# A change to a kernel

A Trainium2 kernel in raw Bass. Each change is traced through the code before it is run; then its result is given, and at the end why.

## The inputs

From the reference program:

~~~python
kernel_name = 'mk_early_fusion_d2_tok_img768_r4_f1f5f2'
~~~

The reference program's inputs, by name, type and shape:

~~~text
x: float32 [16, 3, 96, 96]
txt: float32 [16, 512, 192]
L0_tok_ln_w: float32 [3, 96, 96]
L0_tok_ln_b: float32 [3, 96, 96]
L0_tok_conv_w: float32 [3, 3, 1, 1]
L0_tok_conv_b: float32 [3]
L0_tok_proj_w: float32 [192, 768]
L0_tok_proj_b: float32 [192]
L0_tok_pos_emb: float32 [1, 36, 192]
L0_attn_W_qkv: float32 [192, 576]
L0_attn_W_proj: float32 [192, 192]
L0_attn_b_proj: float32 [192]
L0_attn_proj_mat: float32 [44, 16]
L0_ffn_Wqk: float32 [192, 384]
L0_ffn_bqk: float32 [384]
L0_ffn_Wv: float32 [3, 192, 64]
L0_ffn_bv: float32 [3, 64]
L0_ffn_conv_w: float32 [64, 1, 3]
L0_ffn_conv_b: float32 [64]
L0_ffn_glob: float32 [4, 64]
L0_ffn_pos_bias: float32 [64, 64]
L0_ffn_Wg1: float32 [192, 32]
L0_ffn_bg1: float32 [32]
L0_ffn_Wg2: float32 [32, 3]
L0_ffn_bg2: float32 [3]
L0_ffn_Wp: float32 [192, 192]
L0_ffn_bp: float32 [192]
L1_attn_wq: float32 [192, 192]
L1_attn_bq: float32 [192]
L1_attn_wk: float32 [192, 192]
L1_attn_bk: float32 [192]
L1_attn_wv: float32 [192, 192]
L1_attn_bv: float32 [192]
L1_attn_wo: float32 [192, 192]
L1_attn_bo: float32 [192]
L1_attn_th1_w: float32 [12, 12]
L1_attn_th1_b: float32 [12]
L1_attn_th2_w: float32 [12, 12]
L1_attn_th2_b: float32 [12]
L1_ffn_Ws: float32 [192, 9]
L1_ffn_bs: float32 [9]
L1_ffn_W1: float32 [9, 192, 768]
L1_ffn_b1: float32 [9, 768]
L1_ffn_W2: float32 [9, 768, 192]
L1_ffn_b2: float32 [9, 192]
~~~

## The kernel

This version passes the check below. Parts that the changes do not touch are left out, as marked.

~~~python
from contextlib import ExitStack
import concourse.bass as bass
from concourse import mybir
from concourse.alu_op_type import AluOpType as ALU
ACT = mybir.ActivationFunctionType
AX = mybir.AxisListType
F32, I32, U32 = mybir.dt.float32, mybir.dt.int32, mybir.dt.uint32
B = 16
IMG, PATCH, CH = 96, 16, 3
SIDE = IMG // PATCH
NPATCH = SIDE * SIDE
PIX = CH * PATCH * PATCH
NTXT = 512
N = NPATCH + NTXT
R = 110
T = 5
NP = R * T
LAST = N - R * (T - 1)
D = 192
C = 96
KC = D // C
H = 12
HD = D // H
M = 44
# ... lines 25 to 28 left out
E1 = 9
FF = 768
FC = FF // 128
SL = 128
SLOT_TILES = (B * N + E1 * (SL - 1)) // SL
# ... lines 34 to 40 left out
QH = QT // 2
HQ = H * QH
# ... lines 43 to 54 left out
class Signal:
    def __init__(self, nc, name, per, primed=False):
        self.sem, self.per, self.first = nc.alloc_semaphore(name), per, int(primed)
# ... lines 58 to 64 left out
class Count:
    def __init__(self, nc, name, first=0):
        self.sem, self.first = nc.alloc_semaphore(name), first
# ... lines 68 to 88 left out
def setup(k, A):
    nc = k.nc
    k.wide = nc.alloc_sbuf_tensor("X", [128, B * T, D], F32)
    k.X = k.wide[0:R]
# ... lines 93 to 95 left out
    k.passed = nc.alloc_semaphore("passed")
    k.PS = nc.alloc_psum_tensor("PS", [128, 8, 512], F32)
def patch_tokens(k, A):
    nc, X, PS = k.nc, k.X, k.PS
# ... lines 100 to 103 left out
    with ExitStack() as ctx:
# ... lines 105 to 127 left out
        def sem(name):
            return nc.alloc_semaphore("tk_" + name)
        proj_in, w_in, ln_in, text_in = sem("proj_in"), sem("w_in"), sem("ln_in"), sem("text_in")
        img_in = [sem(f"img_in{j}") for j in range(G3)]
        zeroed, empty, filled, made = sem("zeroed"), sem("empty"), sem("filled"), sem("made")
        step, offset, biased, posted = sem("step"), sem("offset"), sem("biased"), sem("posted")
# ... lines 134 to 136 left out
        with nc.Block() as block:
# ... lines 138 to 156 left out
            def _(sp):
                sp.dma_start(cw[:], row(A["L0_tok_conv_w"].rearrange("o c y x -> (o c y x)"))
                             .broadcast_to([128, CH * CH])).then_inc(proj_in, 16)
                sp.dma_start(projT[:], A["tok_proj_wT"].rearrange("(q p) n -> p q n", p=128)).then_inc(proj_in, 16)
                sp.dma_start(cb[:], row(A["L0_tok_conv_b"]).broadcast_to([128, CH])).then_inc(w_in, 16)
                sp.dma_start(pb[:], row(A["L0_tok_proj_b"]).broadcast_to([W3, D])).then_inc(w_in, 16)
                for j in range(G3):
                    s = slice(j * NPATCH, (j + 1) * NPATCH)
                    sp.dma_start(posb[s], A["L0_tok_pos_emb"][0]).then_inc(w_in, 16)
                for j in range(G3):
                    s = slice(j * NPATCH, (j + 1) * NPATCH)
                    sp.dma_start(lnw[s], A["tok_ln_w_patches"]).then_inc(ln_in, 16)
                    sp.dma_start(lnb[s], A["tok_ln_b_patches"]).then_inc(ln_in, 16)
                for b in range(B):
                    g, j = b // G3, b % G3
                    sp.wait_ge(added, g + 1)
                    sp.dma_start(X[0:NPATCH, b * T, :], y[j * NPATCH:(j + 1) * NPATCH, g, :]).then_inc(placed, 16)
                sp.wait_ge(placed, 16 * B)
            @block.scalar
            def _(act):
# ... lines 177 to 198 left out
            def _(pool):
                pool.memset(mean_of[:], 1.0 / NPATCH).then_inc(filled, 1)
                pool.memset(k.ident[:], 0.0).then_inc(filled, 1)
                pool.memset(k.causal[:], 0.0).then_inc(filled, 1)
                pool.memset(k.mhalf[:], -0.5)
                pool.wait_ge(filled, 1)
                pool.affine_select(out=mean_of[:], in_=mean_of[:], compare_op=ALU.is_ge, fill=0.0, base=0,
                                   pattern=[[-NPATCH, G3], [0, NPATCH]], channel_multiplier=1).then_inc(filled, 1)
                pool.wait_ge(filled, 4)
                pool.affine_select(out=mean_of[:], in_=mean_of[:], compare_op=ALU.is_ge, fill=0.0, base=NPATCH - 1,
                                   pattern=[[NPATCH, G3], [0, NPATCH]], channel_multiplier=-1).then_inc(made, 1)
                pool.affine_select(out=k.ident[:], in_=k.ident[:], compare_op=ALU.not_equal, fill=1.0,
                                   base=0, pattern=[[-1, 128]], channel_multiplier=1).then_inc(made, 1)
                pool.affine_select(out=k.causal[:], in_=k.causal[:], compare_op=ALU.is_ge, fill=NEG,
                                   base=0, pattern=[[-1, R]], channel_multiplier=1)
                pool.wait_ge(varied, 1)
                pool.tensor_tensor(rstd[:], var[:], k.mhalf[0:W3, 0:NG3], ALU.pow).then_inc(powed, 1)
            @block.vector
            def _(dve):
# ... lines 218 to 272 left out
            def _(pe):
# ... lines 274 to 277 left out
                pe.wait_ge(made, 2)
# ... lines 279 to 293 left out
class Norm:
# ... lines 295 to 311 left out
    def dve(self, dve, b):
        k = self.k
        step = Chain(dve, self.dv, b)
# ... lines 315 to 326 left out
        for t in range(T):
            dve.tensor_scalar(self.xn[:, t, :], k.X[:, b * T + t, :], self.mv[:, t, 0:1], self.rstd[:, t:t + 1],
                              ALU.subtract, ALU.mult).then_inc(self.xn_ready.sem, 1)
# ... lines 330 to 333 left out
        PS, ident = self.k.PS, self.k.ident
# ... lines 335 to 342 left out
        PS, W = self.k.PS, (T - 1) * R
# ... lines 344 to 351 left out
def performer(k, A):
    nc, X, PS, ident = k.nc, k.X, k.PS, k.ident
    EPS, HC, PAIRS = 1e-4, H // KC, H // 2
    HALF = 0.125 ** 0.5
    NT = B * T
# ... lines 357 to 359 left out
    PW, HV = 2 * M + 1, HD + 1
# ... lines 361 to 371 left out
    with ExitStack() as ctx:
# ... lines 373 to 375 left out
        w_in, z, tr, cp, ml, mc = (nc.alloc_semaphore("pf_" + n) for n in ("w_in", "z", "tr", "cp", "ml", "mc"))
        NW = 16 * (1 + 4 + 2 + HC)
        pieces = A["L0_attn_W_qkv"].rearrange("(c p) n -> p c n", p=PC)
        with nc.Block() as block:
            @block.sync
            def _(sp):
                sp.dma_start(wqk[:], chunked(A["L0_attn_W_qkv"])[:, :, 0:2 * D]).then_inc(w_in, 16)
                sp.wait_ge(z, 1)
                for h in range(HC):
                    sp.dma_start(feat[h * HD:(h + 1) * HD, h * M:(h + 1) * M], A["attn_proj_matT"]).then_inc(w_in, 16)
                for a in range(2):
                    sp.dma_start(wK[a * PC:(a + 1) * PC, :, HM:HM + D], pieces[:, :, (1 + a) * D:(2 + a) * D]).then_inc(w_in, 16)
                    sp.dma_start(wQ[a * PC:(a + 1) * PC, :, HM:HM + C], pieces[:, :, a * C:(a + 1) * C]).then_inc(w_in, 16)
                sp.dma_start(wp[0:C], chunked(A["L0_attn_W_proj"])).then_inc(w_in, 16)
                sp.dma_start(wp[C:C + 1, KC - 1, :], row(A["L0_attn_b_proj"])).then_inc(w_in, 16)
                sp.wait_ge(w_in, NW)
            @block.gpsimd
            def _(pool):
                pool.memset(own[:], 1.0).then_inc(mc, 1)
                pool.memset(epsrow[:], 0.0).then_inc(mc, 1)
                pool.memset(eps[:], EPS)
                pool.wait_ge(mc, 2)
                pool.affine_select(out=own[:, 0:1], in_=own[:, 0:1], compare_op=ALU.is_gt, fill=0.0, base=M,
                                   pattern=[[0, 1]], channel_multiplier=-1).then_inc(mc, 1)
                pool.affine_select(out=own[:, 1:2], in_=own[:, 1:2], compare_op=ALU.is_ge, fill=0.0, base=-M,
                                   pattern=[[0, 1]], channel_multiplier=1).then_inc(mc, 1)
                pool.affine_select(out=epsrow[:], in_=epsrow[:], compare_op=ALU.not_equal, fill=EPS, base=-2 * M,
                                   pattern=[[0, 2 * M]], channel_multiplier=1)
            @block.vector
            def _(dve):
                dve.memset(feat[:], 0.0).then_inc(z, 1)
                dve.wait_ge(mc, 4)
                dve.tensor_copy(own34[:].rearrange("p (a d) -> p a d", d=HV), own[:].unsqueeze(2).broadcast_to([2 * M, 2, HV]))
                for q in range(2):
                    dve.wait_ge(tr, q + 1)
                    for a in range(2):
                        ins = dve.tensor_copy(wT[:, q, :, :, a * PC:(a + 1) * PC].rearrange("p a c n -> p (a c) n"),
                                              PS[0:C, q, 0:KC * D].rearrange("p (x n) -> p x n", n=PC))
                    ins.then_inc(cp, 1)
                for q in range(2):
                    w, sign = ((wQ, 0.5), (wK, -0.5))[q]
                    for a in range(2):
                        dve.wait_ge(ml, 2 * q + a + 1)
                        rows_a = slice(a * PC, (a + 1) * PC)
                        dve.tensor_scalar(w[rows_a, :, 0:HM], PS[rows_a, 2 + 3 * a:5 + 3 * a, 0:HM], sign, None, ALU.mult) \
                           .then_inc(cp, 1)
            @block.tensor
            def _(pe):
                pe.wait_ge(w_in, NW)
                for q in range(2):
                    for c in range(KC):
                        for ci in range(KC):
                            ins = pe.transpose(PS[0:C, q, c * D + ci * C:c * D + (ci + 1) * C],
                                               wqk[:, ci, q * D + c * C:q * D + (c + 1) * C], ident[0:C, 0:C])
                    ins.then_inc(tr, 1)
                for q in range(2):
                    pe.wait_ge(cp, q + 1)
                    for a in range(2):
                        if q:
                            pe.wait_ge(cp, 3 + a)
                        for c in range(NC):
                            ins = pe.matmul(PS[:, 2 + 3 * a + c, 0:HM],
                                            wT[:, q, a, c, :], feat[:],
                                            start=True, stop=True)
                        ins.then_inc(ml, 1)
    spill = nc.dram_tensor("pf_spill", (B, PC, NC * NP), F32, kind="Internal").ap()
    with ExitStack() as ctx:
# ... lines 443 to 460 left out
        raw = sb("raw", [PW, 2, PAIRS, VW])
# ... lines 462 to 471 left out
        def sem(name):
            return nc.alloc_semaphore("pf_" + name)
# ... lines 474 to 496 left out
        with nc.Block() as block:
            @block.sync
            def _(sp):
# ... lines 500 to 519 left out
            def _(pool):
                pool.memset(low[:], 3.0e38).then_inc(filled, 1)
                pool.memset(e[:, :, :, 2 * M:PW], 1.0).then_inc(filled, 1)
                pool.wait_ge(filled, 2)
                pool.memset(v1[:, :, :, W34:VW], 1.0).then_inc(filled, 1)
                pool.wait_ge(filled, 3)
                pool.memset(oT[C:C + 1, :, :, :], 1.0).then_inc(filled, 1)
                for b in range(B + 2):
                    if b < B:
                        pool.wait_ge(var, b + 1)
                        pool.tensor_tensor(rstd[:, b, :], ve[:, b, :], k.mhalf[0:R, 0:T], ALU.pow).then_inc(powed, 1)
                    if b >= 2:
                        pool.wait_ge(topped, b - 1)
                        pool.partition_all_reduce(stab[:, b - 2:b - 1], top[:, b - 2:b - 1], 128, bass.bass_isa.ReduceOp.max) \
                            .then_inc(stabbed, 1)
            @block.vector
            def _(dve):
# ... lines 537 to 547 left out
                def norm(u):
                    if u < NT:
# ... lines 550 to 553 left out
                        dve.tensor_scalar(xn[:, u % 4], X[:, u, :].rearrange("p (c n) -> p c n", c=NC).unsqueeze(2)
                                          .broadcast_to([R, NC, 2, PC]), mv[:, u, 0:1], rstd[:, u // T, u % T:u % T + 1],
                                          ALU.subtract, ALU.mult).then_inc(xn_in, 1)
# ... lines 557 to 583 left out
                for s in range(KSTEPS):
# ... lines 585 to 603 left out
                    for b in images_at(s, 4):
                        dve.wait_ge(kmax, T * (b + 1))
                        dve.tensor_reduce(top[:, b:b + 1], low[:, T * b:T * b + T], AX.X, ALU.min).then_inc(lowest, 1)
                        dve.wait_ge(lowest, b + 1)
                        dve.tensor_scalar(top[:, b:b + 1], top[:, b:b + 1], -1.0, None, ALU.mult).then_inc(topped, 1)
                    for b in images_at(s - 1, T - 1 + LAG):
                        dve.wait_ge(rawc, b + 1)
                        dve.tensor_tensor(kvo[:, b], raw[0:2 * M, b % 2, :, 0:W34],
                                          own34[:].unsqueeze(1).broadcast_to([2 * M, PAIRS, W34]), ALU.mult).then_inc(kvown, 1)
                    for b in images_at(s - 2, T - 1 + LAG):
                        dve.wait_ge(vsum, b + 1)
                        dve.tensor_tensor(vso[:, b], PS[0:2 * M, VB + b % 2, 0:PAIRS * W34].rearrange("p (j x) -> p j x", x=W34),
                                          own34[:].unsqueeze(1).broadcast_to([2 * M, PAIRS, W34]), ALU.mult).then_inc(vsown, 1)
                dve.wait_ge(stabbed, B)
                dve.tensor_reduce(gmax[:], stab[:], AX.X, ALU.max).then_inc(gm, 1)
                dve.wait_ge(gm, 1)
                dve.tensor_scalar(scale[:], stab[:], gmax[:], None, ALU.subtract).then_inc(gsub, 1)
                def heads(a):
                    return a.rearrange("p (h m) -> p h m", m=M)
                def features(u):
# ... lines 624 to 626 left out
                    dve.tensor_reduce(mq[:, u % 2, :].rearrange("p (a h) -> p a h", a=2), dash, AX.X, ALU.max).then_inc(qmax, 1)
# ... lines 628 to 635 left out
                    dve.tensor_tensor(f[:, u % 4, :].rearrange("p (a h m) -> p a h m", a=2, m=M), dash,
                                      dq[:, u % 2, :].rearrange("p (a h) -> p a h", a=2).unsqueeze(3)
                                      .broadcast_to([R, 2, HC, M]), ALU.subtract).then_inc(qsub, 1)
                def divide(u):
                    if 0 <= u < NT:
# ... lines 641 to 646 left out
                        dve.tensor_tensor(o[:, u % 2, :].rearrange("p (h d) -> p h d", d=HD), on[:, :, 0:HD],
                                          zq[:, u % 2, :].unsqueeze(2).broadcast_to([R, H, HD]), ALU.mult).then_inc(o_in, 1)
# ... lines 649 to 670 left out
            def _(act):
# ... lines 672 to 758 left out
            def _(pe):
# ... lines 760 to 870 left out
def gated_attention(k, A):
    nc, X, PS, ident = k.nc, k.X, k.PS, k.ident
    SCALE = HD0 ** -0.5
    HALF = NP // 2
    PAIRS, KINDS = B // 2, 3
    STEP = T * KINDS
    NS = PAIRS * STEP
# ... lines 878 to 880 left out
    with ExitStack() as ctx:
# ... lines 882 to 891 left out
        w_in = nc.alloc_semaphore("ga_w_in")
# ... lines 893 to 923 left out
        def sem(name):
            return nc.alloc_semaphore("ga_" + name)
# ... lines 926 to 941 left out
        def span(n):
            p, t, kind = place(n)
# ... lines 944 to 967 left out
        number = {}
# ... lines 969 to 990 left out
        with nc.Block() as block:
            @block.sync
            def _(sp):
                for src, n, dst in GROUPS:
                    sp.dma_start(wqk[0:C, :, dst:dst + n], chunked(A["L0_ffn_Wqk"])[:, :, src:src + n]).then_inc(w_in, 16)
                    sp.dma_start(wqk[C:C + 1, KC - 1, dst:dst + n], row(A["L0_ffn_bqk"])[:, src:src + n]).then_inc(w_in, 16)
                for e in range(E0):
                    sp.dma_start(wv[0:C, :, e * HD0:(e + 1) * HD0], chunked(A["L0_ffn_Wv"][e])).then_inc(w_in, 16)
                    sp.dma_start(wv[C:C + 1, KC - 1, e * HD0:(e + 1) * HD0], row(A["L0_ffn_bv"][e])).then_inc(w_in, 16)
                sp.dma_start(wg1[0:C], chunked(A["L0_ffn_Wg1"])).then_inc(w_in, 16)
                sp.dma_start(wg1[C:C + 1, KC - 1, :], row(A["L0_ffn_bg1"])).then_inc(w_in, 16)
                sp.dma_start(wg2[0:HID], A["L0_ffn_Wg2"]).then_inc(w_in, 16)
                sp.dma_start(wg2[HID:HID + 1], row(A["L0_ffn_bg2"])).then_inc(w_in, 16)
                sp.dma_start(wpa[:], A["L0_ffn_Wp"][0:2 * HD0]).then_inc(w_in, 16)
                sp.dma_start(wpb[0:HD0], A["L0_ffn_Wp"][2 * HD0:D]).then_inc(w_in, 16)
                sp.dma_start(wpb[HD0:HD0 + 1], row(A["L0_ffn_bp"])).then_inc(w_in, 16)
                sp.dma_start(cw[:], A["L0_ffn_conv_w"].rearrange("d a w -> d (a w)")).then_inc(w_in, 16)
                sp.dma_start(cb[:], A["L0_ffn_conv_b"].rearrange("(d a) -> d a", a=1)).then_inc(w_in, 16)
                sp.wait_ge(w_in, NW)
            @block.gpsimd
            def _(pool):
# ... lines 1012 to 1016 left out
                def convolve(p, i, part):
# ... lines 1018 to 1021 left out
                    if part == 0:
# ... lines 1023 to 1029 left out
                        pool.tensor_scalar(side[:, 0], src[:, 0:N], cw[:, 0:1], None, ALU.mult).then_inc(convd, 1)
# ... lines 1031 to 1051 left out
                for n in range(FIRST, END):
                    s = n % STEP
                    if 0 <= n < NS:
                        p, t, kind = place(n)
# ... lines 1056 to 1067 left out
            def _(dve):
# ... lines 1069 to 1080 left out
                def norm(p, j):
                    if p < PAIRS and j < 2 * T:
# ... lines 1083 to 1089 left out
                        dve.tensor_scalar(xn[:, m % 4, :], X[:, b * T + t, :], mv[:, b, t, 0:1], rstd[:, p, b % 2, t:t + 1],
                                          ALU.subtract, ALU.mult).then_inc(xn_in, 1)
                def take(n, piece):
                    kind, i, j = piece
# ... lines 1094 to 1104 left out
                    if kind == "L":
                        dve.wait_ge(given[m % 2], m // 2 + 1)
                        lg = PS[0:R, bank, 0:2 * T * E0].rearrange("p (t e) -> p t e", e=E0)
                        base = 15 * p
                        dve.tensor_reduce(gm[:], lg, AX.X, ALU.max).then_inc(gate, 1)
                        dve.wait_ge(gate, base + 1)
                        dve.tensor_tensor(gd[:], lg, wide(gm), ALU.subtract).then_inc(taken[m % 2], 1)
                def wide(a):
                    return a[:].unsqueeze(2).broadcast_to([R, 2 * T, E0])
                def gates_first(p):
                    if p >= PAIRS:
                        return
                    base = 15 * p
                    def done(ins, at):
                        ins.then_inc(gate, 1)
                        dve.wait_ge(gate, base + at)
# ... lines 1121 to 1129 left out
                def gates_last(p):
                    if p >= PAIRS:
                        return
                    base = 15 * p
                    def done(ins, at):
                        ins.then_inc(gate, 1)
                        dve.wait_ge(gate, base + at)
# ... lines 1137 to 1160 left out
                for n in range(FIRST, END):
                    s, p = n % STEP, n // STEP
                    if 0 <= n < NS:
# ... lines 1164 to 1169 left out
                        for u in range(2):
                            dve.tensor_reduce(nmx[:, n % 4, u:u + 1], scores(n, u), AX.X, ALU.max, negate=True).then_inc(peaked, 1)
                    m = n - TAKE
                    if 0 <= m < NS:
                        _, t, kind = place(m)
                        dve.wait_ge(pv, m + 1)
                        if m >= 2 * KINDS:
                            dve.wait_ge(given[number[m // KINDS * KINDS - KINDS - 1 + OUT, "out"] % 2],
                                        number[m // KINDS * KINDS - KINDS - 1 + OUT, "out"] // 2 + 1)
                        if kind < 2:
                            dve.tensor_copy(c01[:, kind, m // KINDS % 2, :], PS[:, VB, 0:R]).then_inc(comb, 1)
# ... lines 1181 to 1199 left out
                    if 0 <= n < NS:
                        _, t, kind = place(n)
# ... lines 1202 to 1207 left out
                    if m is not None:
                        mp, t, _ = place(m)
# ... lines 1210 to 1215 left out
            def _(act):
                def take(n, piece):
                    kind, i, j = piece
# ... lines 1219 to 1286 left out
            def _(pe):
# ... lines 1288 to 1291 left out
                def give(n, piece):
                    kind, i, j = piece
# ... lines 1294 to 1346 left out
                def produce(m, i):
                    p, t, _ = place(m)
# ... lines 1349 to 1354 left out
                def score_pair(n):
                    p, t, kind = place(n)
# ... lines 1357 to 1386 left out
                def values(m):
                    p, t, kind = place(m)
# ... lines 1389 to 1426 left out
def talking_heads(k, A, logits, tokens, turned, wz, bz):
    nc, X, PS, ident = k.nc, k.X, k.PS, k.ident
    HALF, HK = NP // 2, N // 2
    NT = B * NTILE
# ... lines 1431 to 1447 left out
    with ExitStack() as ctx:
# ... lines 1449 to 1451 left out
        w_in, z, cp, blank = (nc.alloc_semaphore("th_" + n) for n in ("w_in", "z", "cp", "blank"))
        NW = 16 * (2 * NC + 4 + 6 * H + 5 + 1 + 2 + 2)
        with nc.Block() as block:
            @block.sync
            def _(sp):
                for c in range(NC):
                    sp.dma_start(wq[0:C, :, c, :], chunked(A["attn1_wqT"])[:, :, c * PC:(c + 1) * PC]).then_inc(w_in, 16)
                    sp.dma_start(wq[C:C + 1, KC - 1, c, :], row(A["L1_attn_bq"])[:, c * PC:(c + 1) * PC]).then_inc(w_in, 16)
                for w, n in ((wk, "k"), (wv, "v")):
                    sp.dma_start(w[0:C], chunked(A[f"attn1_w{n}T"])).then_inc(w_in, 16)
                    sp.dma_start(w[C:C + 1, KC - 1, :], row(A["L1_attn_b" + n])).then_inc(w_in, 16)
                sp.dma_start(ws[0:C], chunked(A["L1_ffn_Ws"])).then_inc(w_in, 16)
                sp.dma_start(ws[C:C + 1, KC - 1, :], row(A["L1_ffn_bs"])).then_inc(w_in, 16)
                sp.wait_ge(w_in, NW)
            @block.scalar
            def _(act):
                for h in range(H):
                    for a in range(2):
                        p = a * PC + h % 4 * HD
                        act.dma_start(th1[p:p + HD, h // 4, :], A["attn1_th1_wT"][h:h + 1].broadcast_to([HD, H])) \
                           .then_inc(w_in, 16)
                act.wait_ge(blank, 3)
                for h in range(H):
                    for s in range(2):
                        p = s * 64 + h * QH
                        act.dma_start(th2[p:p + QH, :], A["attn1_th2_wT"][h:h + 1].broadcast_to([QH, H])).then_inc(w_in, 16)
                        act.dma_start(b1[p:p + QH, :], row(A["L1_attn_th1_b"])[:, h:h + 1].broadcast_to([QH, 1])).then_inc(w_in, 16)
                for h in range(H - 4, H):
                    act.dma_start(wo[h % 4 * 32:h % 4 * 32 + HD, 1, :], A["attn1_woT"][h * HD:(h + 1) * HD, :]).then_inc(w_in, 16)
                act.dma_start(wo[:, 0, :], A["attn1_woT"][0:128, :]).then_inc(w_in, 16)
                for s in range(2):
                    act.dma_start(th2[s * 64 + HQ:s * 64 + HQ + 1, :], row(A["L1_attn_th2_b"])).then_inc(w_in, 16)
                act.dma_start(wo[HD:HD + 1, 1, :], row(A["L1_attn_bo"])).then_inc(w_in, 16)
                act.wait_ge(w_in, NW)
            @block.gpsimd
            def _(pool):
# ... lines 1488 to 1493 left out
                pool.affine_select(out=d3[:, 0:H, :], in_=d3[:, 0:H, :], compare_op=ALU.not_equal, fill=1.0, base=0,
                                   pattern=[[-QH, H], [-1, QH]], channel_multiplier=1).then_inc(z, 1)
                pool.affine_select(out=one[:, 1:2], in_=one[:, 1:2], compare_op=ALU.not_equal, fill=1.0, base=-HD,
                                   pattern=[[0, 1]], channel_multiplier=1).then_inc(z, 1)
                pool.wait_ge(z, 4)
                pool.affine_select(out=d3[:, 0:H, :], in_=d3[:, 0:H, :], compare_op=ALU.not_equal, fill=1.0, base=-64,
                                   pattern=[[-QH, H], [-1, QH]], channel_multiplier=1).then_inc(z, 1)
                pool.wait_ge(z, 5)
                for s in range(2):
                    pool.affine_select(out=d3[:, H, :], in_=d3[:, H, :], compare_op=ALU.not_equal, fill=float(N),
                                       base=-(64 * s + HQ), pattern=[[0, QH]], channel_multiplier=1).then_inc(z, 1)
                    pool.wait_ge(z, 6 + s)
            @block.vector
            def _(dve):
                dve.wait_ge(w_in, NW)
                dve.wait_ge(z, 7)
                dve.tensor_reduce(d2[:], d3[:].rearrange("p h n -> p n h"), AX.X, ALU.add).then_inc(cp, 1)
                dve.tensor_scalar(th1[:], th1[:], HD ** -0.5, None, ALU.mult).then_inc(cp, 1)
                dve.wait_ge(cp, 2)
                dve.tensor_tensor(mix[:], th2[:].unsqueeze(2).broadcast_to([MR, H, QH]),
                                  d2[:].unsqueeze(1).broadcast_to([MR, H, QH]), ALU.mult).then_inc(cp, 1)
    with ExitStack() as ctx:
# ... lines 1516 to 1535 left out
        def sem(name):
            return nc.alloc_semaphore("th_" + name)
# ... lines 1538 to 1580 left out
        with nc.Block() as block:
            @block.sync
            def _(sp):
# ... lines 1584 to 1588 left out
                for n0, n in ((0, R), (R, SL - R)):
                    sp.dma_start(tokens[B * N + n0:B * N + n0 + n], v[0:n, 1].rearrange("p t h d -> p (t h d)")[:, 0:2 * D]).then_inc(cleared, 16)
# ... lines 1591 to 1603 left out
            def _(pool):
# ... lines 1605 to 1629 left out
            def _(dve):
# ... lines 1631 to 1709 left out
                for b, i, n in STEPS:
# ... lines 1711 to 1732 left out
                    if before and is_tile(n - 1) and before[1] in ENDS:
# ... lines 1734 to 1739 left out
                        dve.tensor_tensor(oT[:, :, g * GQ:g * GQ + nq], PS[:, bank, 0:2 * nq].rearrange("p (g n) -> p g n", g=2),
                                          one[:].unsqueeze(2).broadcast_to([128, 2, nq]), ALU.add).then_inc(summed, 1)
# ... lines 1742 to 1747 left out
            def _(act):
# ... lines 1749 to 1810 left out
            def _(pe):
# ... lines 1812 to 1906 left out
                                                    start=t == 0 and hg != 1, stop=t == T - 1 and hg != 0)
                        ins.then_inc(pv, 1)
    outer.close()
def experts(k, A, out):
    nc, X, PS, ident = k.nc, k.X, k.PS, k.ident
# ... lines 1912 to 1918 stand in the diff
            return ctx.enter_context(nc.sbuf_tensor("ex_" + name, shape, dt))
        logits = sb("logits", [R, NT, E1])
        wz = sb("wz", [128, NC, FF])
        bz = sb("bz", [128, FC])
        phase(k, talking_heads, A, logits, tokens, turned, wz, bz)
# ... lines 1924 to 1928 left out
        expert_of = sb("expert_of", [1, SLOT_TILES], I32)
        token_of = sb("token_of", [SL, SLOT_TILES], U32)
        weight_of = sb("weight_of", [SL, SLOT_TILES])
# ... lines 1932 to 1934 left out
        cx = sb("cx", [SL, AHEAD, NC, 2 * PC])
        cxT = sb("cxT", [128, 2, NC, SL])
        cb = sb("cb", [128, 2, FC])
        cy = sb("cy", [SL, 2, D])
        cw = wz[:].rearrange("p c n -> p (c n)").rearrange("p (i c f n) -> p i c f n", i=2, c=NC, n=128)
# ... lines 1940 to 1946 stand in the diff
            x = tmp("x", [128, 2, NC, HALF])
            h = tmp("h", [128, FC, NP])
            ch = h[:].rearrange("p f n -> p (f n)")[:, 0:2 * FC * SL].rearrange("p (i f n) -> p i f n", i=2, n=SL)
            chosen = tmp("chosen", [R, NT, E1])
            e = tmp("e", [R, NT, E1])
            true = tmp("true", [R, T, E1])
            rank = tmp("rank", [R, E1])
            mx = tmp("mx", [R, NT])
            sm = tmp("sm", [R, NT])
            below = tmp("below", [R, R])
            every = tmp("every", [R, R])
            total, earlier, *ahead = (w1[0:R, i].rearrange("p c i n -> p (c i n)")[:, 0:NT * E1]
                                      .rearrange("p (t e) -> p t e", e=E1) for i in range(E1 - 4, E1))
            fill = tmp("fill", [R, JT])
            count = tmp("count", [R, E1])
            tiles = tmp("tiles", [R, E1])
# ... lines 1963 to 1972 stand in the diff
            lane_hot = hot[:, 0:2 * GC * SL].rearrange("p (g i n) -> p g i n", g=2, i=GC)
            tile_hot = hot[:, 2 * GC * SL:2 * GC * (SL + 2 * SLOT_TILES)].rearrange("p (g i v n) -> p g i v n", g=2, i=GC, v=2)
            w_in, w_all = sem("w_in"), sem("w_all")
            x_in = [sem(f"x_in{i}") for i in range(2)]
# ... lines 1977 to 1983 stand in the diff
            FLIP = 11
            LISTS = 6
            LOADS = {4: ((0,), (1,)), 5: ((), (2, 3)), 6: ((5, 6), ()), 7: ((7, 8), ()), 8: ((), (4, 5)), 9: ((), (6, 7)),
                     10: ((), (8,)), 11: ((1, 2), ()), 12: ((3, 4), ())}
            NW = 16 * (3 * E1 - 1)
            with nc.Block() as block:
                @block.sync
                def _(sp):
# ... lines 1992 to 1998 left out
                    sp.dma_start(b1_rows[:], A["L1_ffn_b1"].rearrange("e (f p) -> (e f) p", p=128)).then_inc(rows_in, 16)
                    sp.dma_start(b2[:].rearrange("p e n -> p (e n)"), row(A["L1_ffn_b2"].rearrange("e n -> (e n)"))
                                 .broadcast_to([128, E1 * D])).then_inc(w_in, 16)
                    for b in range(B):
# ... lines 2003 to 2006 left out
                        at = result[b * N:(b + 1) * N]
                        sp.dma_start(at[0:N - LAST].rearrange("(t r) d -> r t d", r=R), X[:, b * T:b * T + T - 1, :]).then_inc(kept, 16)
                        sp.dma_start(at[N - LAST:N], X[0:LAST, b * T + T - 1, :]).then_inc(kept, 16)
                    sp.wait_ge(kept, 32 * B)
                    sp.wait_ge(rows_in, 16)
                    for i in range(2):
                        sp.wait_ge(x_in[i], 16 * B)
                def raise_chosen(act, j):
# ... lines 2015 to 2020 left out
                    for f in range(FC):
                        act.activation(ch[:, j % 2, f, :], PS[:, 2 + 2 * (j % 2) + f // 3, f % 3 * SL:(f % 3 + 1) * SL], ACT.Gelu,
                                       bias=cb[:, j % 2, f:f + 1]).then_inc(cgelu, 1)
                @block.scalar
                def _(act):
                    act.wait_ge(routed, 2)
                    act.activation(e[:], e[:], ACT.Exp).then_inc(exped, 1)
                    for b in range(B):
# ... lines 2029 to 2036 left out
                        if 5 in firsts:
                            act.wait_ge(slotted, 1)
                        if 1 in firsts:
                            act.wait_ge(listed, NG2)
# ... lines 2041 to 2047 left out
                    for j in range(NS):
# ... lines 2049 to 2051 left out
                        act.activation(cxT[:, j % 2].rearrange("p c n -> p (c n)"), PS[:, j % 2, 0:NC * SL], ACT.Copy).then_inc(xcopied, 1)
                        if j:
                            raise_chosen(act, j - 1)
                    raise_chosen(act, NS - 1)
                @block.gpsimd
                def _(pool):
                    pool.iota(rank[:], pattern=[[-1, E1]], base=E1, channel_multiplier=0,
                              allow_small_or_imprecise_dtypes=True).then_inc(masked, 1)
                    pool.memset(true[:], 1.0).then_inc(masked, 1)
                    pool.wait_ge(masked, 2)
                    pool.affine_select(out=true[:, T - 1, :], in_=true[:, T - 1, :], compare_op=ALU.is_ge, fill=0.0,
                                       base=LAST - 1, pattern=[[0, E1]], channel_multiplier=-1).then_inc(masked, 1)
                    pool.memset(below[:], 1.0).then_inc(made, 1)
                    pool.memset(every[:], 1.0).then_inc(made, 1)
                    pool.wait_ge(made, 2)
                    pool.affine_select(out=below[:], in_=below[:], compare_op=ALU.is_ge, fill=0.0, base=-1,
                                       pattern=[[1, R]], channel_multiplier=-1).then_inc(made, 1)
                    pool.iota(fill[:], pattern=[[SL, JT]], base=0, channel_multiplier=0,
# ... lines 2070 to 2081 stand in the diff
                        pool.indirect_dma_start(cx[:, j % AHEAD].rearrange("p c n -> p (c n)"), None, tokens,
                                                bass.IndirectOffsetOnAxis(ap=token_of[:, j:j + 1], axis=0)).then_inc(gathered[j % AHEAD], 16)
                    pool.wait_ge(found, 1)
                    for j in range(AHEAD):
                        pick(j)
                    pool.wait_ge(kept, 32 * B)
                    for j in range(NS):
                        if j + AHEAD < NS:
# ... lines 2090 to 2093 left out
                        pool.indirect_dma_start(result, bass.IndirectOffsetOnAxis(ap=token_of[:, j:j + 1], axis=0), cy[:, j % 2, :], None,
                                                compute_op=ALU.add).then_inc(sent, 16)
                    pool.wait_ge(sent, 16 * NS)
                @block.vector
                def _(dve):
                    n = 0
                    def step(ins):
                        nonlocal n
                        n += 1
                        ins.then_inc(done, 1)
                        dve.wait_ge(done, n)
                    def wide(a):
                        return a[:].unsqueeze(2).broadcast_to([R, NT, E1])
# ... lines 2107 to 2123 left out
                    dve.tensor_reduce(mx[:], logits[:], AX.X, ALU.max).then_inc(routed, 1)
                    dve.wait_ge(routed, 1)
                    dve.tensor_tensor(e[:], logits[:], wide(mx), ALU.subtract).then_inc(routed, 1)
                    dve.wait_ge(exped, 1)
                    step(dve.tensor_reduce(sm[:], e[:], AX.X, ALU.add))
                    step(dve.reciprocal(sm[:], sm[:]))
# ... lines 2130 to 2134 left out
                    step(dve.tensor_tensor(e[:], e[:], wide(prob), ALU.is_equal))
                    dve.wait_ge(masked, 3)
                    step(dve.tensor_tensor(e[:], e[:], rank[:].unsqueeze(1).broadcast_to([R, NT, E1]), ALU.mult))
                    step(dve.tensor_reduce(mx[:], e[:], AX.X, ALU.max))
                    step(dve.tensor_tensor(e[:], e[:], wide(mx), ALU.is_equal))
                    dve.tensor_tensor(chosen[:].rearrange("p (b t) e -> p b t e", t=T), e[:].rearrange("p (b t) e -> p b t e", t=T),
                                      true[:].unsqueeze(1).broadcast_to([R, B, T, E1]), ALU.mult).then_inc(routed, 1)
# ... lines 2142 to 2164 left out
                    full = e[:].rearrange("p t e -> p (t e)")[:, 0:E1 * JT].rearrange("p (e j) -> p e j", j=JT)
                    dve.wait_ge(made, 6)
                    step(dve.tensor_tensor(full, count[:].unsqueeze(2).broadcast_to([R, E1, JT]),
                                           fill[:].unsqueeze(1).broadcast_to([R, E1, JT]), ALU.is_gt))
                    step(dve.tensor_reduce(tiles[:], full, AX.X, ALU.add))
# ... lines 2170 to 2172 left out
                    step(dve.tensor_scalar(start[:], end[:, 0:E1], float(SL), None, ALU.mult))
                    step(dve.tensor_tensor(a[:], a[:], start[:].unsqueeze(1).broadcast_to([R, NT, E1]), ALU.add))
                    add(4)
                    prepare(5)
                    step(dve.tensor_tensor(a[:], a[:], earlier[:], ALU.add))
                    step(dve.tensor_tensor(a[:], a[:], chosen[:], ALU.mult))
                    step(dve.tensor_reduce(mx[:], a[:], AX.X, ALU.add))
                    step(dve.tensor_scalar(sm[:], mx[:], 1.0 / SL, -0.5 + 0.5 / SL, ALU.mult, ALU.add))
# ... lines 2181 to 2190 stand in the diff
                    add(5)
                    def weigh(j):
                        x_of = dve.value_load(expert_of[0:1, j:j + 1], min_val=0, max_val=E1 - 1)
                        if j >= 2:
                            dve.wait_ge(cprod, j - 1)
                            dve.wait_ge(cgelu, FC * (j - 1))
                        dve.tensor_copy(cb[:, j % 2, :], b1[:, x_of, :])
                        dve.tensor_copy(cw[:, j % 2].rearrange("p c f n -> p (c f n)"), w1[:, x_of].rearrange("p c f n -> p (c f n)")) \
                           .then_inc(wcopied, 1)
                    def spread(a, g, n):
# ... lines 2201 to 2207 stand in the diff
                        dve.tensor_tensor(lane_hot[:, g % 2], lane[:].unsqueeze(1).broadcast_to([R, GC, SL]), spread(mx, g, SL), ALU.is_equal)
                        dve.tensor_tensor(tile_hot[:, g % 2, :, 0, :], same, spread(ident_of, g, SLOT_TILES), ALU.mult)
                        dve.tensor_tensor(tile_hot[:, g % 2, :, 1, :], same, spread(prob, g, SLOT_TILES), ALU.mult).then_inc(onehot, 1)
                        dve.wait_ge(onehot, g + 1)
                    dve.wait_ge(slotted, 1)
                    for b in range(6, B):
                        prepare(b)
                        if LISTS <= b < LISTS + NG2 // 2:
                            one_hot(2 * (b - LISTS))
                            one_hot(2 * (b - LISTS) + 1)
                        if b == B - 1:
                            dve.wait_ge(hprod, FC * B)
# ... lines 2220 to 2230 stand in the diff
                            dve.wait_ge(found, 1)
                    for j in range(NS):
                        if j + 2 < NS:
                            weigh(j + 2)
                        x_of = dve.value_load(expert_of[0:1, j:j + 1], min_val=0, max_val=E1 - 1)
# ... lines 2236 to 2242 left out
                def _(pe):
                    for b in range(B):
# ... lines 2245 to 2259 left out
                        if b == FLIP + 1:
                            pe.wait_ge(found, 1)
# ... lines 2262 to 2272 left out
                        if b == 0:
                            pe.wait_ge(routed, 3)
                            pe.wait_ge(made, 3)
# ... lines 2276 to 2281 left out
                        for g in range(2 * (b - LISTS), 2 * (b - LISTS) + 2) if LISTS <= b < LISTS + NG2 // 2 else ():
                            pe.wait_ge(onehot, g + 1)
                            for i in range(GC):
                                u = g * GC + i
                                n = rows(u % T)
                                ins = pe.matmul(PS[:, 7, 0:2 * NS], lane_hot[0:n, g % 2, i, :], tile_hot[0:n, g % 2, i].rearrange("p v n -> p (v n)"),
                                                start=u == 0, stop=u == NT - 1)
# ... lines 2289 to 2295 stand in the diff
                        if j >= 2:
                            pe.wait_ge(xcopied, j - 1)
                        for c in range(NC):
                            ins = pe.transpose(PS[:, j % 2, c * SL:(c + 1) * SL], cx[:, j % AHEAD, c, :], ident[:])
                        ins.then_inc(xturned, 1)
                    def first_product(j):
# ... lines 2302 to 2305 left out
                        for i in range(FC // 2):
                            for c in range(NC):
                                for a in range(2):
                                    s = slice(a * PC, (a + 1) * PC)
                                    ins = pe.matmul(PS[:, 2 + 2 * (j % 2) + a, i * SL:(i + 1) * SL], cw[s, j % 2, c, i, :], cxT[s, j % 2, c, :],
                                                    start=c == 0, stop=c == NC - 1)
                        ins.then_inc(cprod, 1)
                    def second_product(j):
                        x_of = pe.value_load(expert_of[0:1, j:j + 1], min_val=0, max_val=E1 - 1)
# ... lines 2315 to 2323 left out
                    first_product(0)
                    pe.wait_ge(added, T * B)
                    for j in range(NS):
                        if j + 2 < NS:
                            turn_chosen(j + 2)
# ... lines 2329 to 2350 stand in the diff
        @block.sync
        def _(sp):
            dst = out.rearrange("b n d -> n b d")
            for t in range(T):
                sp.dma_start(dst[t * R:t * R + rows(t)], k.X[0:rows(t), t::T, :]).then_inc(stored, 16)
            sp.wait_ge(stored, 16 * T)
def phase(k, run, *args):
    nc = k.nc
    free = set(nc.free_semaphores)
    run(k, *args)
    nc.clear_and_free_semaphores(sorted(free - set(nc.free_semaphores)))
    nc.all_engine_barrier()
# ... lines 2363 to 2410 left out
~~~

## The check

Each version is built for the chip and then run in the instruction-level simulator with its race detector on. The run must end, and the outputs must be finite and agree with the reference within bounds. A version can fail by a data race, a semaphore race, a deadlock, NaN or inf, wrong values, a read of memory that it has not written, or a refusal by the build. The simulator fills memory that was never written with NaN and refuses most reads of bytes that still belong to an earlier tile.

## Change 1, to the kernel above

~~~diff
--- before.py
+++ after.py
@@ -1912,7 +1912,7 @@
     NT, HT, HALF = B * T, B * T // 2, NP // 2
     JT = -(-B * N // SL)
     tokens = nc.dram_tensor("ex_tokens", (B * N + SL, 2 * D), F32, kind="Internal").ap()
-    result = nc.dram_tensor("ex_result", (B * N + SL, D), F32, kind="Internal").ap()
+    result = out.rearrange("b n d -> (b n) d")
     turned = nc.dram_tensor("ex_turned", (B, D, NP), F32, kind="Internal").ap()
     with ExitStack() as ctx:
         def sb(name, shape, dt=F32):
@@ -1940,7 +1940,6 @@
         NS = SLOT_TILES
         def sem(name):
             return nc.alloc_semaphore("ex_" + name)
-        free = set(nc.free_semaphores)
         with ExitStack() as first:
             def tmp(name, shape, dt=F32):
                 return first.enter_context(nc.sbuf_tensor("ez_" + name, shape, dt))
@@ -1963,10 +1962,13 @@
             end = tmp("end", [R, E1 + 1])
             start = tmp("start", [R, E1])
             which = tmp("which", [R, SLOT_TILES])
-            number = tmp("number", [R, SLOT_TILES])
+            number = tmp("number", [SL, SLOT_TILES])
             ident_of = tmp("ident_of", [R, NT])
             lane = tmp("lane", [R, SL])
-            spare = tmp("spare", [SL, 1])
+            last = tmp("last", [SL, SL])
+            raw = tmp("raw", [SL, SLOT_TILES])
+            full = tmp("full", [SL, SLOT_TILES])
+            other = tmp("other", [SL, 1])
             ids = tmp("ids", [SL, SLOT_TILES])
             GC, NG2 = 8, NT // 8
             hot = w1[0:R, 1:5].rearrange("p e c i n -> p (e c i n)")
@@ -1977,7 +1979,7 @@
             hprod, gelu, yprod, biased, added, kept = (sem(n) for n in ("hprod", "gelu", "yprod", "biased", "added", "kept"))
             made, masked, routed, exped, counted, done, slotted = (sem(n) for n in ("made", "masked", "routed", "exped", "counted",
                                                                                     "done", "slotted"))
-            onehot, listed, flipped, found, rows_in = (sem(n) for n in ("onehot", "listed", "flipped", "found", "rows_in"))
+            onehot, listed, copied, flipped, found, rows_in = (sem(n) for n in ("onehot", "listed", "copied", "flipped", "found", "rows_in"))
             gathered = [sem(f"gathered{i}") for i in range(AHEAD)]
             sent, xturned, xcopied, wcopied, cprod, cgelu = (sem(n) for n in ("sent", "xturned", "xcopied", "wcopied", "cprod", "cgelu"))
             vprod, vcopied, scaled = (sem(n) for n in ("vprod", "vcopied", "scaled"))
@@ -2070,12 +2072,14 @@
                               allow_small_or_imprecise_dtypes=True).then_inc(made, 1)
                     pool.iota(number[:], pattern=[[1, SLOT_TILES]], base=0, channel_multiplier=0,
                               allow_small_or_imprecise_dtypes=True).then_inc(made, 1)
-                    pool.iota(ident_of[:].rearrange("p (b t) -> p b t", t=T), pattern=[[N, B], [R, T]], base=-B * N, channel_multiplier=1,
+                    pool.iota(ident_of[:].rearrange("p (b t) -> p b t", t=T), pattern=[[N, B], [R, T]], base=1, channel_multiplier=1,
                               allow_small_or_imprecise_dtypes=True).then_inc(made, 1)
                     pool.iota(lane[:], pattern=[[1, SL]], base=0, channel_multiplier=0,
                               allow_small_or_imprecise_dtypes=True).then_inc(made, 1)
-                    pool.iota(spare[:], pattern=[[0, 1]], base=B * N, channel_multiplier=1,
-                              allow_small_or_imprecise_dtypes=True).then_inc(made, 1)
+                    pool.memset(last[:], 0.0).then_inc(made, 1)
+                    pool.wait_ge(made, 8)
+                    pool.affine_select(out=last[:], in_=last[:], compare_op=ALU.not_equal, fill=1.0, base=1 - SL,
+                                       pattern=[[0, SL]], channel_multiplier=1).then_inc(made, 1)
                     def pick(j):
                         if j >= AHEAD:
                             pool.wait_ge(xturned, j - AHEAD + 1)
@@ -2181,10 +2185,10 @@
                     step(dve.tensor_scalar(sm[:], sm[:], 12582912.0, None, ALU.add))
                     step(dve.tensor_scalar(sm[:], sm[:], -12582912.0, None, ALU.add))
                     step(dve.scalar_tensor_tensor(mx[:], sm[:], -float(SL), mx[:], ALU.mult, ALU.add))
-                    dve.wait_ge(made, 8)
-                    dve.tensor_tensor(ident_of[:], ident_of[:], mx[:], ALU.subtract).then_inc(slotted, 1)
+                    dve.wait_ge(made, 7)
+                    dve.tensor_copy(expert_of[:], number[0:1, :]).then_inc(slotted, 1)
                     past = e[:].rearrange("p t e -> p (t e)")[:, 0:SLOT_TILES * (E1 - 1)].rearrange("p (s e) -> p s e", e=E1 - 1)
-                    step(dve.tensor_tensor(past, number[:].unsqueeze(2).broadcast_to([R, SLOT_TILES, E1 - 1]),
+                    step(dve.tensor_tensor(past, number[0:R].unsqueeze(2).broadcast_to([R, SLOT_TILES, E1 - 1]),
                                            end[:, 1:E1].unsqueeze(1).broadcast_to([R, SLOT_TILES, E1 - 1]), ALU.is_ge))
                     step(dve.tensor_reduce(which[:], past, AX.X, ALU.add))
                     step(dve.tensor_copy(expert_of[:], which[0:1, :]))
@@ -2201,7 +2205,7 @@
                         return a[:, g * GC:(g + 1) * GC].unsqueeze(2).broadcast_to([R, GC, n])
                     def one_hot(g):
                         same = e[:].rearrange("p t e -> p (t e)")[:, 0:GC * SLOT_TILES].rearrange("p (i n) -> p i n", i=GC)
-                        step(dve.tensor_tensor(same, number[:].unsqueeze(1).broadcast_to([R, GC, SLOT_TILES]),
+                        step(dve.tensor_tensor(same, number[0:R].unsqueeze(1).broadcast_to([R, GC, SLOT_TILES]),
                                                spread(sm, g, SLOT_TILES), ALU.is_equal))
                         if g >= 2:
                             dve.wait_ge(listed, g - 1)
@@ -2220,11 +2224,23 @@
                             dve.wait_ge(w_all, NW)
                             weigh(0)
                             weigh(1)
+                        if b == FLIP:
+                            dve.wait_ge(listed, NG2)
+                            dve.tensor_copy(raw[:], PS[:, 7, 0:NS]).then_inc(copied, 1)
                         add(b)
                         if b == FLIP:
                             dve.wait_ge(flipped, 1)
-                            dve.wait_ge(listed, NG2)
-                            step(dve.tensor_scalar(ids[:], PS[:, 7, 0:NS], spare[:, 0:1], None, ALU.add))
+                            step(dve.tensor_scalar(full[:], PS[:, 4, 128:128 + NS], 0.0, None, ALU.is_gt))
+                            step(dve.tensor_scalar(ids[:], number[:], -float(NS), None, ALU.add))
+                            step(dve.tensor_tensor(full[:], full[:], ids[:], ALU.mult))
+                            step(dve.tensor_reduce(other[:], full[:], AX.X, ALU.min))
+                            step(dve.tensor_scalar(full[:], full[:], other[:, 0:1], None, ALU.is_equal))
+                            step(dve.tensor_tensor(full[:], full[:], raw[:], ALU.mult))
+                            step(dve.tensor_reduce(other[:], full[:], AX.X, ALU.add))
+                            step(dve.tensor_scalar(ids[:], raw[:], 0.0, None, ALU.is_equal))
+                            step(dve.tensor_scalar(ids[:], ids[:], other[:, 0:1], None, ALU.mult))
+                            step(dve.tensor_tensor(ids[:], ids[:], raw[:], ALU.add))
+                            step(dve.tensor_scalar(ids[:], ids[:], -1.0, None, ALU.add))
                             dve.tensor_copy(token_of[:], ids[:])
                             dve.tensor_copy(weight_of[:], PS[:, 7, NS:2 * NS])
                             dve.tensor_copy(b1[:].rearrange("p e f -> p (e f)"), PS[:, 4, 256:256 + E1 * FC]).then_inc(found, 1)
@@ -2289,7 +2305,10 @@
                             ins.then_inc(listed, 1)
                         if b == FLIP:
                             pe.wait_ge(rows_in, 16)
+                            pe.wait_ge(made, 9)
+                            pe.wait_ge(copied, 1)
                             pe.wait_ge(added, T * (b + 1))
+                            pe.matmul(PS[:, 4, 128:128 + NS], last[:], raw[:], start=True, stop=True)
                             pe.transpose(PS[:, 4, 256:256 + E1 * FC], b1_rows[:], ident[0:E1 * FC, 0:E1 * FC]).then_inc(flipped, 1)
                     def turn_chosen(j):
                         pe.wait_ge(gathered[j % AHEAD], 16 * (j // AHEAD + 1))
@@ -2329,22 +2348,6 @@
                         if j + 1 < NS:
                             first_product(j + 1)
                         second_product(j)
-        nc.clear_and_free_semaphores(sorted(free - set(nc.free_semaphores)))
-        nc.all_engine_barrier()
-        whole = result[0:B * N].rearrange("n d -> (n d)").rearrange("(j p f) -> j p f", j=B, p=48)
-        target = out.rearrange("b n d -> (b n d)").rearrange("(j p f) -> j p f", j=B, p=48)
-        stored = nc.alloc_semaphore("stored")
-        with nc.Block() as block:
-            @block.sync
-            def _(sp):
-                for j in range(0, B, 2):
-                    sp.dma_start(target[j], whole[j]).then_inc(stored, 16)
-                sp.wait_ge(stored, 16 * B)
-            @block.scalar
-            def _(act):
-                for j in range(1, B, 2):
-                    act.dma_start(target[j], whole[j]).then_inc(stored, 16)
-                act.wait_ge(stored, 16 * B)
 def store(k, out):
     with k.nc.Block() as block:
         stored = k.nc.alloc_semaphore("stored")
~~~

### Trace

1. Hunks in order.
 - `result` becomes a view of `out` with B*N rows; the spare rows go.
 - The early `free = set(...)` goes.
 - `number` grows to [SL, SLOT_TILES]; `spare` goes; `last`, `raw`, `full` and `other` are added.
 - Semaphore `copied` is added.
 - Pool: `ident_of` has base 1; the `spare` iota is replaced by a memset and an affine_select on `last`, both on `made`.
 - DVE: `wait_ge(made, 7)`, and a copy of `number` into `expert_of` carries `slotted`.
 - `number[0:R]` is used in `past` and `one_hot`.
 - DVE at FLIP: `raw` is copied from bank 7 before `add(b)`, then an eleven-step chain through `full`, `ids` and `other`.
 - PE at FLIP: two more waits and a matmul into bank 4, columns 128 to 204.
 - The final copy from `result` to `out` goes, with `stored` and the clear.

2. Sizes. N = 36 + 512 = 548 and B*N = 8768. SLOT_TILES = (8768 + 9*127)//128 = 77 = NS. NT = 80, NG2 = 10, JT = 69, R = 110, E1 = 9, LAST = 108.

3. Does `result` as a view of `out` hold? sp writes all 548 rows of each image on `kept`, 32 per image. Pool does `wait_ge(kept, 32 * B)` before the first scatter-add, and `wait_ge(sent, 16 * NS)` ends the queue. Nothing printed reads `result` after that, so dropping the copy leaves no dangling wait. Every index must now be below 8768.

4. Do the `made` counts fit? below 1, every 2, below's select 3, fill 4, number 5, ident_of 6, lane 7, `last` memset 8, then pool waits 8, select 9. DVE waits 7, which covers `number`, `ident_of` and `lane`. PE waits 9 before reading `last`. These agree.

5. What is `last`? The predicate is p - 127 != 0, so partition 127 is filled with 1.0 and the others stay 0. The matmul `last.T @ raw` therefore gives raw[127, n] on every partition, nonzero when tile n is full. Operands are [128,128] and [128,77], the output [128,77] lies inside one bank, and columns 128..204 miss the transpose at 256..309. It is legal.

6. Can `copied` deadlock? DVE at b = 11 waits `listed` 10. Groups 8 and 9 are made by DVE at b = 10 and consumed by PE at b = 10. The copy then precedes `add(11)`. PE at b = 11 waits `copied` and `added` 60, and DVE supplies both before it waits `flipped`. The printed lines show no cycle. ACT reloads w1[1] at b = 11 only after `listed` 10, and DVE no longer needs `hot` there.

7. `slotted` now rides on the `expert_of` copy. ACT waits for it before loading over w1[5], where `total` lies. The readers of `a` and `earlier` precede it on DVE and each `step` waited on `done`, so the meaning holds. The later `step(dve.tensor_copy(expert_of[:], which[0:1, :]))` overwrites the placeholder behind completed steps on a FIFO engine.

8. Intended arithmetic: `raw` is token + 1, or 0 for an empty lane. The first full tile has the smallest `number - 77`, all values negative, so `min` picks it. The `is_equal` mask times `raw`, summed, gives its token + 1 per lane. Empty lanes then receive that token with weight 0. Since 8768/9 > 127, a full tile exists. A token holds one slot, so no index repeats inside one DMA.

9. Do padded lanes now race between scatters? Two tiles may name the same real row. The Trainium skill's DMA page says another accumulate landing between the read and the write is lost unless the earlier semaphore is waited for. Lines 2090 to 2093, where such a wait would stand, are left out, so this stays open.

10. Which object does `full` name in the DVE block? The tensor is `full = tmp("full", [SL, SLOT_TILES])` in the enclosing scope. Inside `def _(dve):`, though, the untouched line reads `full = e[:].rearrange("p t e -> p (t e)")[:, 0:E1 * JT].rearrange("p (e j) -> p e j", j=JT)`. It stands at the body level of `_`, beside `dve.wait_ge(made, 6)`, so `full` is local to the whole function. The loop `for b in range(6, B)` with the FLIP code is in the same function body, not in a nested def. Between the two, only lines 2170 to 2172 are unprinted.

11. Following it: at b = 11 `full[:]` is therefore the view of `e`, shape [110, 9, 69], 621 elements per partition. The first new step is `dve.tensor_scalar(full[:], PS[:, 4, 128:128 + NS], 0.0, None, ALU.is_gt)`: output [110, 9, 69], input [128, 77]. Partition counts differ (110 against 128) and element counts differ (621 against 77). An instruction has one active channel count, as the Trainium skill's SBUF page states, so this operand pair has no valid form.

12. The next lines repeat it. `tensor_tensor(full[:], full[:], ids[:], ALU.mult)` mixes [110, 9, 69] with [128, 77]. `tensor_reduce(other[:], full[:], AX.X, ALU.min)` would reduce [110, 9, 69] to [110, 9] but is given [128, 1]. The tensor declared as `full` in the outer scope is never written or read by any printed line.

13. Would it survive without a shape check? The count of written elements would be wrong, or `ids` would hold wrong indices, but tracing the instruction comes before either.

14. SBUF space: `last` 512, `raw` 308, `full` 308 and `other` 4 bytes, less 4 for `spare`, add about 1.1 KiB. Several shapes are hidden, so the total cannot be formed.

15. Weighing. The algorithm, counts and waits close, except for the hidden scatter ordering, which is only possible. The shadowed `full` is certain on every schedule and is met while the program is being built, before any simulation. The forecast is a refusal by the build on the mismatched shapes of the first `full` step.

Verdict before the run: the build refuses it (chance of passing: 4 in 100).

### Result

The version was refused by the build.

~~~text
AssertionError: tensor_scalar partition size mismatch: AP[0] has 110 partitions, AP[1] has 128 partitions
  line 2411, in kernel: build(nc, args, out)
  line 2376, in build: experts(k, A, out)
  line 2101, in experts: @block.vector
  line 2233, in _: step(dve.tensor_scalar(full[:], PS[:, 4, 128:128 + NS], 0.0, None, ALU.is_gt))
~~~

## Trying a fix

Steps 10 and 11 found it: AP[0], 110 partitions, is the local `full`, the `e` view; AP[1], 128, is `PS[:, 4, 128:128 + NS]`. The new tensor needs its own name; renaming it, not the old view, also spares any likely use in the left-out lines 2170 to 2172.

~~~diff
--- before.py
+++ after.py
@@ -1968,5 +1968,5 @@
             last = tmp("last", [SL, SL])
             raw = tmp("raw", [SL, SLOT_TILES])
-            full = tmp("full", [SL, SLOT_TILES])
+            full_tiles = tmp("full", [SL, SLOT_TILES])
             other = tmp("other", [SL, 1])
             ids = tmp("ids", [SL, SLOT_TILES])
@@ -2231,11 +2231,11 @@
                         if b == FLIP:
                             dve.wait_ge(flipped, 1)
-                            step(dve.tensor_scalar(full[:], PS[:, 4, 128:128 + NS], 0.0, None, ALU.is_gt))
+                            step(dve.tensor_scalar(full_tiles[:], PS[:, 4, 128:128 + NS], 0.0, None, ALU.is_gt))
                             step(dve.tensor_scalar(ids[:], number[:], -float(NS), None, ALU.add))
-                            step(dve.tensor_tensor(full[:], full[:], ids[:], ALU.mult))
-                            step(dve.tensor_reduce(other[:], full[:], AX.X, ALU.min))
-                            step(dve.tensor_scalar(full[:], full[:], other[:, 0:1], None, ALU.is_equal))
-                            step(dve.tensor_tensor(full[:], full[:], raw[:], ALU.mult))
-                            step(dve.tensor_reduce(other[:], full[:], AX.X, ALU.add))
+                            step(dve.tensor_tensor(full_tiles[:], full_tiles[:], ids[:], ALU.mult))
+                            step(dve.tensor_reduce(other[:], full_tiles[:], AX.X, ALU.min))
+                            step(dve.tensor_scalar(full_tiles[:], full_tiles[:], other[:, 0:1], None, ALU.is_equal))
+                            step(dve.tensor_tensor(full_tiles[:], full_tiles[:], raw[:], ALU.mult))
+                            step(dve.tensor_reduce(other[:], full_tiles[:], AX.X, ALU.add))
                             step(dve.tensor_scalar(ids[:], raw[:], 0.0, None, ALU.is_equal))
                             step(dve.tensor_scalar(ids[:], ids[:], other[:, 0:1], None, ALU.mult))
~~~

Every operand of the chain becomes [128, 77] or [128, 1], and the older view keeps its name. No count or byte changes. Repeated rows across scatters are likely ordered already, since the old `spare` rows were also shared by all tiles. Left-out lines could still hide a nonzero product for empty lanes or another reused name; passing remains the likelier outcome. Chance of passing: 82 in 100.

The patched version passed the check.

The patched version passed the check, so the renamed chain builds and gives values within bounds there; it was not run on a chip. The patch cures the fault and gives up no part of the change. Renaming the older view of `e` would be another place to mend, but the try guessed that left-out lines 2170 to 2172 may use it. That the scatters of padded lanes are ordered also rested on left-out lines.

## Why change 1 failed

Python's scoping decides the case: a name assigned anywhere in a function body is local to all of it, unless the function declares it `nonlocal` or `global`, so the new chain never reached the tensor of the enclosing scope. That rule and the code give the shadowing; the message gives the demand for equal partition counts. Before the change, the vector body's `full` had no namesake in the printed lines, and its printed uses all wanted the view of `e`.

On a chip. The build refuses this version, so no program exists and nothing reaches a chip.

The trace in hindsight. The forecast of a refusal was right. Step 10 decided it by asking which object `full` names inside the vector body, and step 11 followed that object into the instruction that the build refused.

Step 9 rested on left-out lines about waits between the scatter-adds, and the refusal says nothing about them. The patched version keeps the same padded-lane scheme and passed the check, which settles nothing for the chip. The placeholder copy of step 7 was not run in the refused version; it ran in the patched version. Step 13's guess at behaviour without a shape check was not run in either.

To carry over. When a change adds a buffer in an enclosing scope of a Python-built kernel, search each engine function that uses it for an assignment to the same name, and work out the shape of the object the new lines really receive.
